# A change to a kernel

A Trainium2 kernel in raw Bass. Each change is traced through the code before it is run; then its result is given, and at the end why.

## The inputs

From the reference program:

~~~python
kernel_name = 'mk_decoder_postln_d1_seqx_r8_329ef3'
~~~

The reference program's inputs, by name, type and shape:

~~~text
x: float32 [4, 256, 256]
ctx_1024: float32 [4, 256, 128]
L0_attn_Wq: float32 [256, 256]
L0_attn_bq: float32 [256]
L0_attn_Wk: float32 [256, 256]
L0_attn_bk: float32 [256]
L0_attn_Wv: float32 [256, 256]
L0_attn_bv: float32 [256]
L0_attn_Wo: float32 [256, 256]
L0_attn_bo: float32 [256]
L0_attn_Wi: float32 [256, 1]
L0_attn_bi: float32 [1]
L0_xattn_in_proj_w: float32 [256, 128]
L0_xattn_conv_w: float32 [256, 4]
L0_xattn_conv_b: float32 [256]
L0_xattn_x_proj_w: float32 [40, 256]
L0_xattn_dt_proj_w: float32 [256, 8]
L0_xattn_dt_proj_b: float32 [256]
L0_xattn_A_log: float32 [256, 16]
L0_xattn_D: float32 [256]
L0_ffn_router_w: float32 [256, 8]
L0_ffn_router_b: float32 [8]
L0_ffn_expert_w: float32 [8, 256, 256]
L0_ffn_expert_b: float32 [8, 256]
L0_ffn_out_w: float32 [256, 256]
L0_ffn_out_b: float32 [256]
~~~

## The kernel

This version passes the check below. Parts that the changes do not touch are left out, as marked.

~~~python
from contextlib import ExitStack
import numpy as np
import concourse.bass as bass
from concourse import mybir
F32 = mybir.dt.float32
F32R = mybir.dt.float32r
BF16 = mybir.dt.bfloat16
ALU = mybir.AluOpType
ACT = mybir.ActivationFunctionType
AX = mybir.AxisListType
P = 128
B, S, H = 4, 256, 256
DC = 128
TOK = B * S
NT = TOK // P
HC = H // P
NH, HD = 16, 16
HPC = P // HD
TIDX = max(1, int(S * 0.2))
MINTOK = 32
SLOTS = 52
PAIRS = NH // 2
UNUSED = 12
SC = 2 * SLOTS
NS, TAPS, DR = 16, 4, 8
E = 8
HALF = TOK // 2
HT = NT // 2
NPAIR = NS // 2
ITER = 2 * NPAIR
EPS = 1e-5
LAG = 2
MOE0 = NPAIR + LAG + 2
PER_ITER = 2
DIRECT = MOE0
UNITS = HT * E // 2
TURN_AFTER = {17: 2, 20: 3, 22: 4, 25: 5, 29: 6}
PROJ_AFTER = {18: 2, 21: 3, 23: 4, 26: 5, 30: 6}
RESIDUAL_AFTER = {17: 2, 20: 3, 23: 4, 26: 5, 30: 6}
NORM_AFTER = {18: 2, 22: 3, 24: 4, 27: 5, 31: 6}
BIAS = 64
A_INP, A_CW, A_CB, A_XP, A_DTB, A_AL, A_D, A_END = np.cumsum([0, H, 2 * TAPS, 2, 2 * P, 2, 2 * NS, 2]).tolist()
C_ID, C_WI, C_BQ, C_BI, C_M8, C_IOTA, C_TRI, C_VM, C_VD, C_TR8, C_ON2, C_END = np.cumsum(
    [0, P, 2 * P, 2, 1, HPC, SLOTS, 2 * S, 2, 2, E * E, P]).tolist()
def decoder_layer(nc, ctxT, pkA, dtpT, pkC, xT, x, wq, wk, wv, wo, rows, headones, sel, bo, ob, ew, rw, ow, eb, rb, out):
    with ExitStack() as ctx:
        def sb(name, shape, dt=F32):
            return ctx.enter_context(nc.sbuf_tensor(name, shape, dt))
        def psum(name, shape):
            return ctx.enter_context(nc.psum_tensor(name, shape, F32))
        def sem(name):
            return ctx.enter_context(nc.semaphore(name))
        psS = psum("psS", [P, 4, 512])
        psB = psum("psB", [P, 512])
        psA = psum("psA", [P, 3, 512])
# ... lines 56 to 83 left out
        ident = c[:, C_ID:C_ID + P]
# ... lines 85 to 103 left out
        s_eb = du[BIAS:P, :, :].rearrange("p e t -> p (e t)")
        psm = sb("psm", [P, 2, 512])
        r1 = dtl = psm[:, :, :].rearrange("p e l -> p (e l)")
        impc = sb("impc", [P, NT])
        junk = sb("junk", [P, S])
# ... lines 109 to 117 left out
        QT = sb("QT", [P, HC, TOK])
# ... lines 119 to 121 left out
        Vbd = sb("Vbd", [SC, B * PAIRS, 2, HD + 1])
        mx = sb("mx", [P, NH])
        mTn = sb("mTn", [NH, P], F32R)
        Pm = sb("Pm", [P, PAIRS, SC])
        s_dtpT = Pm[:, 0:3, :].rearrange("p j s -> p (j s)")[:, 0:H]
        s_ho = Pm[0:NH, :, :].rearrange("p (m j) s -> p m (j s)", m=HC)
        PT = sb("PT", [SC, PAIRS, P])
        s_rows = PT[0:1, 0:4, :].rearrange("p (i j) t -> p i (j t)", i=2)
        rden = sb("rden", [P, NH])
        On = junk
        OT = sb("OT", [P, HC, P])
# ... lines 133 to 153 left out
        cT = OT
        names = ["ctxT", "pkA", "dtpT", "pkC", "xT", "x", "wq", "wk", "wv", "wo", "rows", "ho", "sel", "bo", "ob",
                 "rw", "rb", "ow", "eb"]
        L = {n: sem("ld_" + n) for n in names}
        inproj_mm, xc_ok, th_ok, u_ok, xdbl_mm = sem("inproj_mm"), sem("xc_ok"), sem("th_ok"), sem("u_ok"), sem("xdbl_mm")
        part1_ok, dtl_ok, rest_ok, part2_ok, bc_ok = (sem(n) for n in ("part1_ok", "dtl_ok", "rest_ok", "part2_ok", "bc_ok"))
        dt_mm, spm_ok, spe_ok, spl_ok, delta_ok, du_ok = (sem(n) for n in ("dt_mm", "spm_ok", "spe_ok", "spl_ok", "delta_ok", "du_ok"))
        aexp_ok, aneg_ok, diag_ok, prep_ok = (sem(n) for n in ("aexp_ok", "aneg_ok", "diag_ok", "prep_ok"))
        imp_mm, imp_ok, impc_mm, onehot_ok, qt_mm, qt_ok = (sem(n) for n in ("imp_mm", "imp_ok", "impc_mm", "onehot_ok", "qt_mm", "qt_ok"))
        xsel_mm, xs_ok, kt_mm, v_mm, bdk_ok, vbd_ok, ho_ok = (sem(n) for n in ("xsel_mm", "xs_ok", "kt_mm", "v_mm", "bdk_ok", "vbd_ok", "ho_ok"))
        score_mm, max_ok, mT_mm, mTn_ok, shift_mm, probs_ok, pT_mm, pT_ok, av_mm, on_ok, oT_mm, oT_ok, wo_mm = (
            sem(n) for n in ("score_mm", "max_ok", "mT_mm", "mTn_ok", "shift_mm", "probs_ok", "pT_mm", "pT_ok", "av_mm",
                             "on_ok", "oT_mm", "oT_ok", "wo_mm"))
        xb_ok, y1_ok, mv1_ok, rs1_ok, x1_ok, zt_ok, z_ok = (sem(n) for n in ("xb_ok", "y1_ok", "mv1_ok", "rs1_ok", "x1_ok", "zt_ok", "z_ok"))
        b_mm, bb_ok, c_mm, dA_ok, dBu_ok, scan_ok, prod_ok, sum_mm = (
            sem(n) for n in ("b_mm", "bb_ok", "c_mm", "dA_ok", "dBu_ok", "scan_ok", "prod_ok", "sum_mm"))
        ysum_ok, yg_ok, yT_mm, y2_ok, rs2_ok, x2_ok, x2T_mm, x2h_ok, x2l_ok, x2b_ok = (
            sem(n) for n in ("ysum_ok", "yg_ok", "yT_mm", "y2_ok", "rs2_ok", "x2_ok", "x2T_mm", "x2h_ok", "x2l_ok", "x2b_ok"))
        hi_ok, lo_ok, rt_mm, lg_ok, ls_ok, le_ok, gate_ok = (sem(n) for n in ("hi_ok", "lo_ok", "rt_mm", "lg_ok", "ls_ok", "le_ok", "gate_ok"))
        ex_mm, ge_ok, mix_ok, cT_mm, cT_ok, ow_mm, y3_ok, rs3_ok, fin_ok = (
            sem(n) for n in ("ex_mm", "ge_ok", "mix_ok", "cT_mm", "cT_ok", "ow_mm", "y3_ok", "rs3_ok", "fin_ok"))
        mv2_ok, mv3_ok, ewh_ok, ewl_ok, ebh_ok, ebl_ok, top_ok = (
            sem(n) for n in ("mv2_ok", "mv3_ok", "ewh_ok", "ewl_ok", "ebh_ok", "ebl_ok", "top_ok"))
        lgT_ok, lgt_mm, nm_ok, count_ok = (sem(n) for n in ("lgT_ok", "lgt_mm", "nm_ok", "count_ok"))
        stats_ok, stats2_ok, rden_ok = sem("stats_ok"), sem("stats2_ok"), sem("rden_ok")
        psm_ok = [sem(f"psm{e}_ok") for e in range(2)]
        ew_ld = [sem(f"ld_ew{q}") for q in range(4)]
        dve_step, pool_step, stored = sem("dve_step"), sem("pool_step"), sem("stored")
        X4 = [psS[:, 2 * e:2 * e + 2, :].rearrange("p n (b l) -> p (n b) l", b=2) for e in range(2)]
        yps = [psS[:, e, :] for e in range(2)]
        def turned(t):
            return (psA if t < HT else psS)[:, (t % HT) // 2, (t % 2) * H:(t % 2 + 1) * H]
        def pair_end(t):
            return t - t % 2 + 2
        def router_bank(hb):
            return psA[:, 2, :] if hb == 0 else psS[:, 2, :]
        def expert_bank(i):
            return psA[:, i % 2, :] if i < UNITS else (psS[:, 3, :], psA[:, 0, :], psA[:, 1, :], psS[:, 2, :])[i % 4]
# ... lines 192 to 195 left out
        def _(sp):
# ... lines 197 to 201 left out
            for dst, src, n in ((s_eb, eb, "eb"), (s_x[:], x, "x"), (s_wk[:], wk, "wk"), (s_wv[:], wv, "wv"),
                                (s_wo[:], wo, "wo")):
                sp.dma_start(dst, src).then_inc(L[n], 16)
            sp.wait_ge(qt_mm, 4)
# ... lines 206 to 211 left out
        def _(pe):
            def in_proj(e):
                for n in range(2):
                    mm = pe.matmul(psS[:, 2 * e + n, :], a[:, A_INP + e * P:A_INP + (e + 1) * P],
                                   s_ctxT[:, n * 512:(n + 1) * 512], start=True, stop=True)
                mm.then_inc(inproj_mm, 1)
            def importance(n):
                dst = psB[:, :] if n == 0 else psA[:, 0, :]
                for k in range(HC):
                    mm = pe.matmul(dst, c[:, C_WI + k * P:C_WI + (k + 1) * P], s_xT[:, k, n * 512:(n + 1) * 512],
                                   start=k == 0, stop=k == HC - 1)
                mm.then_inc(imp_mm, 1)
            def queries(i):
                m, n = i // 2, i % 2
                if i >= 2:
                    pe.wait_ge(qt_ok, i - 1)
                if i == 1:
                    pe.wait_ge(imp_ok, 2)
                for k in range(HC):
                    mm = pe.matmul(psA[:, 2 if n == 0 else 0, :], s_wq[:, k, m * P:(m + 1) * P],
                                   s_xT[:, k, n * 512:(n + 1) * 512], start=k == 0, stop=k == HC - 1)
                mm.then_inc(qt_mm, 1)
            def x_proj(e):
                pe.wait_ge(u_ok, e + 1)
                if e == 0:
                    pe.wait_ge(xc_ok, 1)
                for n in range(2):
                    mm = pe.matmul(psS[:, n, :], a[:, A_XP + e * P:A_XP + (e + 1) * P], u[:, e, n * 512:(n + 1) * 512],
                                   start=e == 0, stop=e == 1)
                    if e == 1:
                        mm.then_inc(xdbl_mm, 1)
            def delta_proj(e):
                for n in range(2):
                    bank = 2 + n if e == 0 else n
                    mm = pe.matmul(psS[:, bank, :], s_dtpT[32:32 + DR, e * P:(e + 1) * P],
                                   dtl[32:32 + DR, n * 512:(n + 1) * 512], start=True, stop=True)
                mm.then_inc(dt_mm, 1)
            def bcast_b(k, j):
                hb, n = k // NPAIR, 2 * (k % NPAIR) + j
                if 2 * k + j >= 1:
                    pe.wait_ge(bb_ok, 2 * k + j)
                pe.matmul(psB[:, :], s_sel[:, n, :], stack[:, hb * 512:(hb + 1) * 512],
                          start=True, stop=True).then_inc(b_mm, 1)
            def bcast_c(k):
                hb, p = k // NPAIR, k % NPAIR
                if k >= 1:
                    pe.wait_ge(prod_ok, 2 * k)
                for j in range(2):
                    mm = pe.matmul(psS[:, 2 + j, :], s_sel[:, NS + 2 * p + j, :], stack[:, hb * 512:(hb + 1) * 512],
                                   start=True, stop=True)
                mm.then_inc(c_mm, 1)
            def skip_sum(hb):
                for e in range(2):
                    if hb == 1:
                        pe.wait_ge(ysum_ok, e + 1)
                    pe.matmul(yps[e], diagD[:, e, :], u[:, e, hb * 512:(hb + 1) * 512], start=True, stop=False)
            def state_sum(k, e):
                pe.wait_ge(psm_ok[e], k + 1)
                pe.matmul(yps[e], ident, psm[:, e, :], start=False, stop=k % NPAIR == NPAIR - 1).then_inc(sum_mm, 1)
            def direct_sum(k):
                pe.wait_ge(prod_ok, 2 * k + 1)
                for j in range(2):
                    mm = pe.matmul(yps[0], ident, hs[:, 0, j * 512:(j + 1) * 512], start=False,
                                   stop=k % NPAIR == NPAIR - 1 and j == 1)
                mm.then_inc(sum_mm, 1)
            def scores(un):
                b, t = un // 2, un
                if un >= 1:
                    pe.wait_ge(pT_ok, un)
                for m in range(HC):
                    mm = pe.matmul(psA[:, m, 0:HPC * SLOTS], QT[:, m, t * P:(t + 1) * P],
                                   bdK[:, m * B + b, :, :], start=True, stop=True)
                mm.then_inc(score_mm, 1)
            def max_turn(un):
                pe.wait_ge(max_ok, un + 1)
                if un >= 2:
                    pe.wait_ge(oT_ok, un - 1)
                pe.transpose(psA[0:NH, 2, 0:P], mx[:, :], ident).then_inc(mT_mm, 1)
            def shift(un):
                pe.wait_ge(mTn_ok, un + 1)
                for m in range(HC):
                    mm = pe.matmul(psA[:, m, 0:HPC * SLOTS], mTn[:, :], ho_r[:, m, :], start=False, stop=True,
                                   skip_group_check=True)
                mm.then_inc(shift_mm, 1)
            def probs_turn(un):
                pe.wait_ge(probs_ok, un + 1)
                for j in range(PAIRS):
                    mm = pe.transpose(psA[0:SC, j // 4, (j % 4) * P:(j % 4 + 1) * P], Pm[:, j, :], ident)
                mm.then_inc(pT_mm, 1)
            def mix_values(un):
                pe.wait_ge(pT_ok, un + 1)
                if un >= 1:
                    pe.wait_ge(oT_ok, un)
                    pe.wait_ge(y1_ok, un)
                for j in range(PAIRS):
                    mm = pe.matmul(psA[:, 2, P + 34 * j:P + 34 * (j + 1)], PT[:, j, :],
                                   Vbd[:, (un // 2) * PAIRS + j, :, :], start=True, stop=True)
                mm.then_inc(av_mm, 1)
            def out_turn(un):
                pe.wait_ge(on_ok, un + 1)
                for m in range(HC):
                    mm = pe.transpose(psA[:, 2, m * P:(m + 1) * P], On[:, m * P:(m + 1) * P], ident)
                mm.then_inc(oT_mm, 1)
            def out_proj(un):
                pe.wait_ge(oT_ok, un + 1)
                for m in range(HC):
                    mm = pe.matmul(psA[:, 2, 256:512], OT[:, m, :], s_wo[:, m, :], start=m == 0, stop=m == HC - 1)
                mm.then_inc(wo_mm, 1)
# ... lines 320 to 330 left out
            for t in range(NT):
                mm = pe.transpose(psA[:, 1, t:t + 1], imp[0:1, t * P:(t + 1) * P], ident[0:1, 0:1])
            mm.then_inc(impc_mm, 1)
            queries(1)
# ... lines 335 to 343 left out
            pe.wait_ge(L["sel"], 16)
            bcast_b(0, 0)
            queries(3)
            bcast_b(0, 1)
            bcast_b(1, 0)
            bcast_b(1, 1)
            pe.wait_ge(onehot_ok, 1)
            pe.wait_ge(prep_ok, 1)
            pe.wait_ge(L["x"], 16)
            pe.wait_ge(qt_ok, 4)
            for k in range(HC):
                if k == 1:
                    pe.wait_ge(delta_ok, 1)
                    bcast_c(0)
                for b in range(B):
                    for q in range(2):
# ... lines 360 to 383 left out
            def values(b):
                dst = psA[0:SC, b // 2, (b % 2) * H:(b % 2 + 1) * H]
                for k in range(HC):
                    pe.matmul(dst, xs[:, k, b, :, :], s_wv[:, k, :], start=k == 0, stop=False)
                pe.matmul(dst, occ[:, b, :, :], s_rows[0:1, 1, :], start=False, stop=True).then_inc(v_mm, 1)
            values(0)
            def y_turns(hb):
                pe.wait_ge(yg_ok, 2 * (hb + 1))
                if hb == 0:
                    pe.wait_ge(pT_ok, NT)
                else:
                    pe.wait_ge(ysum_ok, 4)
                for t in range(hb * HT, (hb + 1) * HT):
                    b, q = t // 2, t % 2
                    for e in range(2):
                        mm = pe.transpose(turned(t)[:, e * P:(e + 1) * P],
                                          yg[:, e, (b % 2) * S + q * P:(b % 2) * S + (q + 1) * P], ident)
                    mm.then_inc(yT_mm, 1)
            def x2_turn(t):
                pe.wait_ge(x2_ok, t + 1)
                pe.wait_ge(y2_ok, pair_end(t))
                for m in range(HC):
                    mm = pe.transpose(turned(t)[:, m * P:(m + 1) * P], x2[:, t, m * P:(m + 1) * P], ident)
                mm.then_inc(x2T_mm, 1)
            def router(hb):
                if hb == 0:
                    pe.wait_ge(hi_ok, 1)
                    pe.wait_ge(lo_ok, 1)
                    pe.wait_ge(y1_ok, NT)
                else:
                    pe.wait_ge(prod_ok, 2 * ITER)
                pe.wait_ge(x2l_ok, HT * (hb + 1))
                i = 0
                for m in range(HC):
                    for xx in (x2h[hb], x2l[hb]):
                        for ww in (rw_hi, rw_lo):
                            i += 1
                            mm = pe.matmul(router_bank(hb)[0:E, :], ww[:, m, :], xx[:, :, m, :], start=i == 1, stop=i == 4 * HC)
                mm.then_inc(rt_mm, 1)
            def router_turn(hb):
                pe.wait_ge(lgT_ok, hb + 1)
                for t in range(HT):
                    mm = pe.transpose(router_bank(hb)[:, t * E:(t + 1) * E], lgT[:, t * P:(t + 1) * P], ident[0:E, 0:E])
                mm.then_inc(lgt_mm, 1)
            def expert_pair(i):
                t, q = i // (E // 2), i % (E // 2)
                if i == 0:
                    pe.wait_ge(ebl_ok, 1)
                    pe.wait_ge(x2l_ok, HT)
                elif 2 <= i < UNITS:
                    pe.wait_ge(ge_ok, i - 1)
                elif UNITS <= i < UNITS + 4:
                    pe.wait_ge(ge_ok, UNITS)
                    pe.wait_ge(prod_ok, 2 * ITER)
                    if i == UNITS + 3:
                        pe.wait_ge(lg_ok, 2)
                elif i >= UNITS + 4:
                    pe.wait_ge(ge_ok, i - 3)
                cols = slice(q * 512, (q + 1) * 512)
                dst = expert_bank(i)
                pe.matmul(dst, ones2r[:, :], eb_st[:, cols], start=True, stop=False)
                for m in range(HC):
                    pe.matmul(dst, x2h[t // HT][:, t % HT, m, :], ew_hi[:, m, cols], start=False, stop=False)
                    pe.matmul(dst, x2h[t // HT][:, t % HT, m, :], ew_lo[:, m, cols], start=False, stop=False)
                    mm = pe.matmul(dst, x2l[t // HT][:, t % HT, m, :], ew_hi[:, m, cols], start=False, stop=m == HC - 1)
                mm.then_inc(ex_mm, 1)
            def mixed_turn(t):
                pe.wait_ge(mix_ok, E * (t + 1))
                if t == 0:
                    pe.wait_ge(lg_ok, 1)
                if t >= 1:
                    pe.wait_ge(y3_ok, t)
                for m in range(HC):
                    mm = pe.transpose(psA[:, 2, m * P:(m + 1) * P], cmb[:, t % 2, m * P:(m + 1) * P], ident)
                mm.then_inc(cT_mm, 1)
            def mixed_proj(t):
                if t == 0:
                    pe.wait_ge(L["ow"], 16)
                pe.wait_ge(cT_ok, t + 1)
                if t >= 1:
                    pe.wait_ge(y3_ok, t)
                for m in range(HC):
                    mm = pe.matmul(psA[:, 2, H:2 * H], cT[:, m, :], s_ow[:, m, :], start=m == 0, stop=m == HC - 1)
                mm.then_inc(ow_mm, 1)
            for k in range(ITER):
                first, second = k - LAG, k - LAG - 1
                if first >= 2 and first < NT:
                    scores(first)
                if 1 <= k <= DIRECT:
                    state_sum(k - 1, 0)
                if first == 0:
                    pe.wait_ge(bdk_ok, 1)
                    pe.wait_ge(vbd_ok, 1)
                    pe.wait_ge(ho_ok, 1)
                if first in (0, 1):
                    scores(first)
                if 1 <= k < ITER - 2:
                    bcast_b(k + 2, 0)
                if 0 <= first < NT:
                    max_turn(first)
                if k >= 1:
                    state_sum(k - 1, 1)
                if k == 1:
                    values(1)
                if 0 <= first < NT:
                    shift(first)
                if 0 <= second < NT:
                    mix_values(second)
                if k >= MOE0:
                    expert_pair(PER_ITER * (k - MOE0))
                if k >= DIRECT:
                    direct_sum(k)
                if k == MOE0 - 1:
                    for t in range(HT):
                        x2_turn(t)
                if 1 <= k < ITER - 2:
                    bcast_b(k + 2, 1)
                if 0 <= first < NT:
                    probs_turn(first)
                if second == 0:
                    pe.wait_ge(L["wo"], 16)
                if 0 <= second < NT:
                    out_turn(second)
                    out_proj(second)
                if k == NPAIR:
                    skip_sum(1)
                if k == MOE0 - 2:
                    y_turns(0)
                if k == MOE0 + 3:
                    mixed_turn(0)
                if k >= MOE0:
                    expert_pair(PER_ITER * (k - MOE0) + 1)
                if k == 1:
                    values(2)
                if 1 <= k < ITER - 1:
                    bcast_c(k + 1)
                if k == 1:
                    values(3)
                if k == MOE0 + 3:
                    mixed_proj(0)
                if k == MOE0 - 1:
                    router(0)
                    router_turn(0)
            state_sum(ITER - 1, 1)
            expert_pair(8)
            expert_pair(9)
            y_turns(1)
            mixed_turn(1)
            expert_pair(10)
            mixed_proj(1)
            expert_pair(11)
            for t in range(HT, NT):
                x2_turn(t)
# ... lines 537 to 551 left out
        def _(act):
# ... lines 553 to 555 left out
            def exps(k, e):
                hb, p = k // NPAIR, k % NPAIR
                act.wait_ge(aneg_ok, 1)
                if k >= 1:
                    act.wait_ge(scan_ok, 2 * (k - 1) + e + 1)
                for j in range(2):
                    o = dA[:, e, j, :, 1:]
                    i = delta[:, e, hb * 512:(hb + 1) * 512].rearrange("p (b l) -> p b l", b=2)[:, :, 1:]
                    x_ = act.activation(o, i, ACT.Exp, scale=aneg[:, e * NS + 2 * p + j:e * NS + 2 * p + j + 1])
                x_.then_inc(dA_ok, 1)
            def copy_b(k, j):
                act.wait_ge(b_mm, 2 * k + j + 1)
                if k >= 2:
                    act.wait_ge(dBu_ok, 2 * (k - 1))
                act.copy(Bb[:, k % 2, j * 512:(j + 1) * 512], psB[:, :]).then_inc(bb_ok, 1)
            def weight_high(q):
                act.wait_ge(ew_ld[q], 16)
                act.copy(ew_hi[:, q // 2, (q % 2) * TOK:(q % 2 + 1) * TOK], ew_in[q]).then_inc(ewh_ok, 1)
            def bias_high():
                act.wait_ge(L["eb"], 16)
                act.copy(eb_st[:, :], s_eb).then_inc(ebh_ok, 1)
            def router_high():
                act.wait_ge(L["rw"], 16)
                act.copy(rw_hi[:, :, :], s_rw[:, :, :])
                act.copy(ones2r[:, :], ones2[:, :]).then_inc(hi_ok, 1)
# ... lines 581 to 588 left out
            def copy_q(i):
                m, n = i // 2, i % 2
                act.wait_ge(qt_mm, i + 1)
                act.activation(QT[:, m, n * 512:(n + 1) * 512], psA[:, 2 if n == 0 else 0, :], ACT.Identity,
                               bias=c[:, C_BQ + m:C_BQ + m + 1]).then_inc(qt_ok, 1)
# ... lines 594 to 616 left out
            for e in range(2):
                act.wait_ge(spe_ok, e + 1)
                act.activation(spm[:, e, :], spe[:, e, :], ACT.Ln, bias=onescol[:, 0:1]).then_inc(spl_ok, 1)
            copy_b(0, 0)
            copy_q(3)
            copy_b(0, 1)
            copy_b(1, 0)
            act.wait_ge(L["ho"], 16)
            act.wait_ge(dt_mm, 2)
# ... lines 626 to 630 left out
            exps(0, 1)
            copy_b(1, 1)
            act.wait_ge(xsel_mm, 1)
            act.wait_ge(spl_ok, 2)
            sel_in = psA[:, 1, 0:HC * B * SLOTS].rearrange("p (k b s) -> p k b s", k=HC, s=SLOTS)
            for d in range(2):
                act.copy(xs[:, :, :, d, :], sel_in)
                act.copy(occ[:, :, d, :], psA[0:1, 0, 0:B * SLOTS].rearrange("p (b s) -> p b s", s=SLOTS)).then_inc(xs_ok, 1)
            def block_keys():
                act.wait_ge(kt_mm, 1)
                for h in range(HPC):
                    i = act.activation(bdK[:, :, h, :], psA[:, 2, 0:HC * B * SLOTS].rearrange("p (g s) -> p g s", s=SLOTS),
                                       ACT.Copy, scale=c[:, C_M8 + h:C_M8 + h + 1])
                i.then_inc(bdk_ok, 1)
            def norm1(t):
                act.wait_ge(nm_ok, t + 1)
                act.activation(x1[:, t, :], x1[:, t, :], ACT.Identity, scale=rs1[:, t:t + 1], bias=nm1[:, t:t + 1]
                               ).then_inc(x1_ok, 1)
            def copy_sums(hb):
                for e in range(2):
                    act.wait_ge(sum_mm, 2 * (NPAIR * (hb + 1) - 1) + e + 1)
                    if hb == 1:
                        act.wait_ge(yg_ok, e + 1)
                    act.copy(ysum[:, e, :], yps[e]).then_inc(ysum_ok, 1)
            def gate_tanh(t):
                act.wait_ge(x1_ok, t + 1)
                act.activation(zt[:, t, :], x1[:, t, :], ACT.Tanh, scale=0.5).then_inc(zt_ok, 1)
            def x2_high(t):
                act.wait_ge(x2T_mm, pair_end(t))
                act.copy(x2h[t // HT][:, t % HT, :, :].rearrange("p m t -> p (m t)"), turned(t)).then_inc(x2h_ok, 1)
            def copy_logits(hb):
                if hb == 0:
                    act.wait_ge(L["rb"], 16)
                else:
                    act.wait_ge(lgt_mm, 1)
                act.wait_ge(rt_mm, hb + 1)
                act.activation(lgT, router_bank(hb)[0:E, :], ACT.Identity, bias=s_rb[:, 0:1]).then_inc(lgT_ok, 1)
            def gate_exp(hb):
                act.wait_ge(ls_ok, hb + 1)
                act.activation(le[:, :, :], ls[:, :, :], ACT.Exp).then_inc(le_ok, 1)
            def gelu(i):
                act.wait_ge(ex_mm, i + 1)
                if i >= 4:
                    act.wait_ge(mix_ok, 2 * (i - 3))
                act.activation(ge[:, i % 4, :], expert_bank(i), ACT.Gelu_apprx_tanh).then_inc(ge_ok, 1)
            def copy_mixed(t):
                act.wait_ge(cT_mm, t + 1)
                if t >= 1:
                    act.wait_ge(ow_mm, t)
                act.copy(cT[:, :, :].rearrange("p m t -> p (m t)"), psA[:, 2, 0:H]).then_inc(cT_ok, 1)
            for k in range(ITER):
                first, second = k - LAG, k - LAG - 1
                if k + 1 < ITER:
                    exps(k + 1, 0)
                if 1 <= k < ITER - 2:
                    copy_b(k + 2, 0)
                if k + 1 < ITER:
                    exps(k + 1, 1)
                if k == 0:
                    copy_b(2, 0)
                if k == 1:
                    block_keys()
                if 0 <= first < NT:
                    act.wait_ge(mT_mm, first + 1)
                    if first >= 1:
                        act.wait_ge(shift_mm, first)
                    act.mul(mTn[:, :], psA[0:NH, 2, 0:P], -1.0).then_inc(mTn_ok, 1)
                if k == MOE0:
                    gate_exp(0)
                if k == MOE0 - 1:
                    for t in range(HT):
                        x2_high(t)
                if 0 <= first < NT:
                    act.wait_ge(shift_mm, first + 1)
                    if first >= 1:
                        act.wait_ge(pT_mm, first)
                    act.activation(Pm[:, :, :].rearrange("p (m j) s -> p m (j s)", m=HC), psA[:, 0:2, 0:HPC * SLOTS],
                                   ACT.Exp, scale=float(HD) ** -0.5).then_inc(probs_ok, 1)
                if k == NPAIR:
                    copy_sums(0)
                if k + 2 < ITER:
                    copy_b(k + 2, 1)
                if 0 <= first < NT:
                    act.wait_ge(pT_mm, first + 1)
                    if first >= 1:
                        act.wait_ge(av_mm, first)
                    act.copy(PT[:, :, :].rearrange("p (m j) s -> p m (j s)", m=2), psA[0:SC, 0:2, :]).then_inc(pT_ok, 1)
                if 0 <= second < NT:
                    act.wait_ge(oT_mm, second + 1)
                    if second >= 1:
                        act.wait_ge(wo_mm, second)
                    act.copy(OT[:, :, :].rearrange("p m t -> p (m t)"), psA[:, 2, 0:256]).then_inc(oT_ok, 1)
                if 0 <= k - LAG - 2 < NT:
                    norm1(k - LAG - 2)
                    gate_tanh(k - LAG - 2)
                if k == MOE0 - 1:
                    copy_logits(0)
                if k == MOE0 + 3:
                    copy_mixed(0)
                if k == MOE0:
                    act.wait_ge(qt_mm, 4)
                if k >= MOE0:
                    for j in range(PER_ITER):
                        gelu(PER_ITER * (k - MOE0) + j)
            copy_sums(1)
            gelu(8)
# ... lines 737 to 754 left out
        def _(dve):
            steps = [0]
            def link(ins):
                steps[0] += 1
                ins.then_inc(dve_step, 1)
                dve.wait_ge(dve_step, steps[0])
# ... lines 761 to 771 left out
            def silu(e):
                dve.wait_ge(th_ok, e + 1)
                dve.scalar_tensor_tensor(u[:, e, :], th[:, e, :], 1.0, xc[:, e, :], ALU.add, ALU.mult).then_inc(u_ok, 1)
# ... lines 775 to 787 left out
            def delta_in(e):
                return psS[:, 2 if e == 0 else 0:4 if e == 0 else 2, :].rearrange("p n l -> p (n l)")
# ... lines 790 to 805 left out
            def clamped(e):
                dve.wait_ge(dt_mm, e + 1)
                dve.tensor_scalar(spm[:, e, :], delta_in(e), a[:, A_DTB + e:A_DTB + e + 1], 40.0, ALU.add,
                                  ALU.min).then_inc(spm_ok, 1)
# ... lines 810 to 820 left out
            for e in range(2):
                i = dve.tensor_scalar(diagD[:, e, :], ident, a[:, A_D + e:A_D + e + 1], None, ALU.mult)
            i.then_inc(diag_ok, 1)
            link(dve.tensor_tensor(rank[:, :], gtc[:, :], eqc[:, :], ALU.add))
# ... lines 825 to 838 left out
            def block_values():
                dve.wait_ge(v_mm, B)
                for g in range(2):
                    dve.tensor_tensor(Vbd[:, g * 2 * PAIRS:(g + 1) * 2 * PAIRS, :, 0:HD],
                                      psA[0:SC, g, :].rearrange("p (g h d) -> p g h d", h=2, d=HD),
                                      c[0:SC, C_VM:C_VM + 2].unsqueeze(1).unsqueeze(3).to_broadcast([SC, 2 * PAIRS, 2, HD]),
                                      ALU.mult)
                dve.tensor_copy(Vbd[:, :, :, HD:HD + 1],
                                c[0:SC, C_VD:C_VD + 2].unsqueeze(1).unsqueeze(3).to_broadcast([SC, B * PAIRS, 2, 1])
                                ).then_inc(vbd_ok, 1)
            def scan(k, e):
                dve.wait_ge(dA_ok, 2 * k + e + 1)
                dve.wait_ge(dBu_ok, 2 * k + e + 1)
                if k >= 1 and (e == 1 or k <= DIRECT):
                    dve.wait_ge(psm_ok[e], k)
                if k > DIRECT and e == 0:
                    dve.wait_ge(sum_mm, 2 * k - 1)
                dve.tensor_tensor_scan(hs[:, e, :], dA[:, e, :, :, :].rearrange("p j b l -> p (j b l)"), dBu[:, e, :],
                                       0.0, ALU.mult, ALU.add).then_inc(scan_ok, 1)
            def times_c(k, e):
                dve.wait_ge(c_mm, k + 1)
                dve.wait_ge(scan_ok, 2 * k + e + 1)
                dve.tensor_tensor(hs[:, e, :], hs[:, e, :], cps.rearrange("p n l -> p (n l)"), ALU.mult).then_inc(prod_ok, 1)
            def add_pair(k):
                dve.wait_ge(prod_ok, 2 * k + 1)
                if k >= 1:
                    dve.wait_ge(sum_mm, 2 * (k - 1) + 1)
                dve.tensor_tensor(psm[:, 0, :], hs[:, 0, 0:512], hs[:, 0, 512:1024], ALU.add).then_inc(psm_ok[0], 1)
            def score_max(un):
                dve.wait_ge(score_mm, un + 1)
                if un >= 1:
                    dve.wait_ge(mT_mm, un)
                dve.tensor_reduce(mx[:, :].rearrange("p (m h) -> p m h", m=HC),
                                  psA[:, 0:2, 0:HPC * SLOTS].rearrange("p m (h s) -> p m h s", s=SLOTS), AX.X, ALU.max
                                  ).then_inc(max_ok, 1)
            def attention_sums(un):
                dve.wait_ge(av_mm, un + 1)
                if un >= 1:
                    dve.wait_ge(oT_mm, un)
                if un + 1 < NT:
                    dve.wait_ge(mTn_ok, un + 2)
                o = psA[:, 2, P:P + NH * (HD + 1)].rearrange("p (h d) -> p h d", d=HD + 1)
                dve.reciprocal(rden[:, :].unsqueeze(2), o[:, :, HD:HD + 1]).then_inc(rden_ok, 1)
            def normalise(un):
                dve.wait_ge(rden_ok, un + 1)
                o = psA[:, 2, P:P + NH * (HD + 1)].rearrange("p (h d) -> p h d", d=HD + 1)
                dve.tensor_tensor(On[:, :].rearrange("p (h d) -> p h d", d=HD), o[:, :, 0:HD],
                                  rden[:, :].unsqueeze(2).to_broadcast([P, NH, HD]), ALU.mult).then_inc(on_ok, 1)
            def moments(y, mv, done):
                link(dve.bn_stats(st[:, :], y))
                dve.bn_aggr(mv, st[:, :]).then_inc(done, 1)
            def residual1(t):
                dve.wait_ge(wo_mm, t + 1)
                dve.wait_ge(xb_ok, t + 1)
                dve.tensor_tensor(x1[:, t, :], psA[:, 2, 256:512], xb[:, t, :], ALU.add).then_inc(y1_ok, 1)
            def stats1(t):
                dve.wait_ge(y1_ok, t + 1)
                dve.bn_stats(st[:, :], x1[:, t, :]).then_inc(stats_ok, 1)
            def moments1(t):
                dve.wait_ge(stats_ok, t + 1)
                dve.bn_aggr(mv1[:, t, :], st[:, :]).then_inc(mv1_ok, 1)
            def gate_z(t):
                dve.wait_ge(zt_ok, t + 1)
                dve.scalar_tensor_tensor(zt[:, t, :], zt[:, t, :], 1.0, x1[:, t, :], ALU.add, ALU.mult).then_inc(z_ok, 1)
            def gated(hb, e):
                dve.wait_ge(ysum_ok, 2 * hb + e + 1)
                dve.wait_ge(z_ok, 4 * (hb + 1))
                if hb == 1:
                    dve.wait_ge(yT_mm, HT)
                dve.scalar_tensor_tensor(yg[:, e, :].rearrange("p (b l) -> p b l", b=2),
                                         ysum[:, e, :].rearrange("p (b l) -> p b l", b=2), 0.5,
                                         zt[:, :, :].rearrange("p (b e) l -> p b e l", e=2)[:, 2 * hb:2 * hb + 2, e, :],
                                         ALU.mult, ALU.mult).then_inc(yg_ok, 1)
# ... lines 912 to 922 left out
            def norm2(t):
                dve.wait_ge(rs2_ok, t + 1)
                dve.tensor_scalar(x2[:, t, :], x2[:, t, :], mv2[:, t, 0:1], rs2[:, t:t + 1], ALU.subtract,
                                  ALU.mult).then_inc(x2_ok, 1)
            def x2_low(t):
                dve.wait_ge(x2h_ok, pair_end(t))
                dve.tensor_tensor(x2l[t // HT][:, t % HT, :, :].rearrange("p m t -> p (m t)"), turned(t),
                                  x2h[t // HT][:, t % HT, :, :].rearrange("p m t -> p (m t)").bitcast(F32), ALU.subtract
                                  ).then_inc(x2l_ok, 1)
# ... lines 932 to 947 left out
            def gate_weights(hb):
                dve.wait_ge(le_ok, hb + 1)
                dve.wait_ge(top_ok, hb + 1)
                link(dve.tensor_tensor(le[:, :, :], le[:, :, :], rk8[:, :, :], ALU.mult))
                link(dve.tensor_reduce(gs[:, :], le[:, :, :], AX.X, ALU.add))
                link(dve.reciprocal(gr[:, :], gs[:, :]))
                link(dve.tensor_tensor(gates[:, hb * HT:(hb + 1) * HT, :], le[:, :, :],
                                       gr[:, :].unsqueeze(2).to_broadcast([P, HT, E]), ALU.mult))
            def mix_part(i, h):
                t, q = i // (E // 2), i % (E // 2)
                o, x_ = cmb[:, t % 2, :], 2 * q + h
                if x_ == 0 and t >= 2:
                    dve.wait_ge(cT_mm, t - 1)
                if h == 0:
                    dve.wait_ge(ge_ok, i + 1)
                if x_ > 0:
                    dve.wait_ge(mix_ok, 2 * i + h)
                g, src = gates[:, t, x_:x_ + 1], ge[:, i % 4, h * H:(h + 1) * H]
                if x_ == 0:
                    dve.tensor_scalar(o, src, g, None, ALU.mult).then_inc(mix_ok, 1)
                else:
                    dve.scalar_tensor_tensor(o, src, g, o, ALU.mult, ALU.add).then_inc(mix_ok, 1)
            def mix(i):
                mix_part(i, 0)
                mix_part(i, 1)
            def residual3(t):
                dve.wait_ge(ow_mm, t + 1)
                dve.wait_ge(x2b_ok, t // HT + 1)
                dve.tensor_tensor(y3[:, t % 2, :], psA[:, 2, H:2 * H], x2b[:, t, :], ALU.add).then_inc(y3_ok, 1)
                dve.wait_ge(y3_ok, t + 1)
                moments(y3[:, t % 2, :], mv3[:, t, :], mv3_ok)
            def norm3(t):
                dve.wait_ge(rs3_ok, t + 1)
                dve.tensor_scalar(fin[:, t, :], y3[:, t % 2, :], mv3[:, t, 0:1], rs3[:, t:t + 1], ALU.subtract,
                                  ALU.mult).then_inc(fin_ok, 1)
            for k in range(ITER):
                first, second = k - LAG, k - LAG - 1
                scan(k, 0)
                scan(k, 1)
                if 0 <= k - LAG - 2 < NT:
                    residual1(k - LAG - 2)
                if first == 0:
                    block_values()
                if 2 <= first < NT:
                    score_max(first)
                if 0 <= k - LAG - 2 < NT:
                    stats1(k - LAG - 2)
                if k == MOE0 - 1:
                    for t in range(HT):
                        norm2(t)
                times_c(k, 0)
                if 0 <= k - LAG - 2 < NT:
                    moments1(k - LAG - 2)
                if k > MOE0:
                    mix_part(PER_ITER * (k - MOE0 - 1), 0)
                times_c(k, 1)
                if first in (0, 1):
                    score_max(first)
                if k == MOE0:
                    gate_ranks(0)
                if k > MOE0:
                    mix_part(PER_ITER * (k - MOE0 - 1), 1)
                    mix(PER_ITER * (k - MOE0 - 1) + 1)
                if k < DIRECT:
                    add_pair(k)
                if 0 <= second < NT:
                    attention_sums(second)
                if 0 <= k - LAG - 3 < NT:
                    gate_z(k - LAG - 3)
                if 0 <= second < NT:
                    normalise(second)
                if k == NPAIR:
                    gated(0, 0)
                    gated(0, 1)
                if k == MOE0 - 2:
                    residuals2(0)
                if k == MOE0 - 1:
                    for t in range(HT):
                        x2_low(t)
                if k == MOE0:
                    gate_weights(0)
            mix(6)
# ... lines 1030 to 1060 left out
        def _(pool):
            steps = [0]
            def link(ins):
                steps[0] += 1
                ins.then_inc(pool_step, 1)
                pool.wait_ge(pool_step, steps[0])
            def rstd(mv, ve, rs, t, done, ready, n=1):
                pool.wait_ge(ready, t + n)
                link(pool.tensor_scalar(ve[:, t:t + n], mv[:, t:t + n, 1], EPS, 1.0, ALU.add, ALU.mult))
                pool.tensor_tensor(rs[:, t:t + n], ve[:, t:t + n], mhalf[:, t:t + n], ALU.pow).then_inc(done, n)
            def add_bias(hb):
                pool.wait_ge(x2_ok, HT * (hb + 1))
                pool.wait_ge(L["ob"], 16)
                pool.tensor_tensor(x2b[:, hb * HT:(hb + 1) * HT, :], x2[:, hb * HT:(hb + 1) * HT, :],
                                   s_ob[:, :].unsqueeze(1).to_broadcast([P, HT, H]), ALU.add).then_inc(x2b_ok, 1)
            def add_pair(k):
                pool.wait_ge(prod_ok, 2 * k + 2)
                if k >= 1:
                    pool.wait_ge(sum_mm, 2 * k)
                pool.tensor_tensor(psm[:, 1, :], hs[:, 1, 0:512], hs[:, 1, 512:1024], ALU.add).then_inc(psm_ok[1], 1)
            for e in range(2):
                pool.memset(dA[:, e, :, :, 0:1], 0.0)
            pool.memset(mhalf[:, :], -0.5)
            pool.memset(onescol[:, :], 1.0).then_inc(prep_ok, 1)
            pool.wait_ge(prep_ok, 1)
            for q in range(4):
                pool.wait_ge(ewh_ok, q + 1)
                part = slice((q % 2) * TOK, (q % 2 + 1) * TOK)
# ... lines 1089 to 1096 left out
            pool.wait_ge(L["bo"], 16)
            for k in range(ITER):
                hb = k // NPAIR
                for e in range(2):
                    pool.wait_ge(du_ok, e + 1)
                    pool.wait_ge(bb_ok, 2 * k + 2)
                    if k >= 1:
                        pool.wait_ge(scan_ok, 2 * (k - 1) + e + 1)
                    pool.tensor_tensor(dBu[:, e, :].rearrange("p (j l) -> p j l", j=2),
                                       Bb[:, k % 2, :].rearrange("p (j l) -> p j l", j=2),
                                       du[:, e, hb * 512:(hb + 1) * 512].unsqueeze(1).to_broadcast([P, 2, 512]),
                                       ALU.mult).then_inc(dBu_ok, 1)
                    if e == 1 and 0 <= k - LAG - 3 < NT:
                        t = k - LAG - 3
                        rstd(mv1, ve1, rs1, t, rs1_ok, mv1_ok)
                        pool.wait_ge(rs1_ok, t + 1)
# ... lines 1113 to 1116 left out
                if 1 <= k <= NT:
                    pool.wait_ge(xsel_mm, 1)
                    pool.tensor_tensor(xb[:, k - 1, :], s_x[:, k - 1, :], s_bo[:, :], ALU.add).then_inc(xb_ok, 1)
                if k == MOE0 - 1:
                    rstd(mv2, ve2, rs2, 0, rs2_ok, mv2_ok, HT)
                if k == MOE0 + 1:
                    add_bias(0)
            add_pair(ITER - 1)
            rstd(mv3, ve3, rs3, 0, rs3_ok, mv3_ok)
            rstd(mv2, ve2, rs2, HT, rs2_ok, mv2_ok, HT)
# ... lines 1127 to 1129 left out
def constants():
# ... lines 1131 to 1140 left out
    ones2[[BIAS, BIAS + 32]] = 1
    headones = np.zeros((NH, HC, HPC, SLOTS), np.float32)
    for h in range(NH):
        headones[h, h // HPC, h % HPC] = 1
    sel = np.zeros((P, 2 * NS, P), np.float32)
    for r in range(2 * NS):
        for first in (0, 64, 96):
            sel[first + r, r] = 1
    return np.eye(P, dtype=np.float32), mask8, iota, tri, own, own * weight[:, None], tri8, ones2, headones.reshape(NH, HC, -1), sel
def chunked(w):
    return np.ascontiguousarray(w.reshape(2, P, -1).transpose(1, 0, 2))
def kernel(**inputs):
# ... lines 1153 to 1156 left out
    at, xa, ff = ({k[len(p):]: v for k, v in g.items() if k.startswith(p)} for p in ("L0_attn_", "L0_xattn_", "L0_ffn_"))
    ident, mask8, iota, tri, own, weight, tri8, ones2, headones, sel = constants()
    x = g["x"].reshape(TOK, H)
    def flat(v):
        return chunked(v).reshape(P, -1)
# ... lines 1162 to 1182 left out
    for name, v in arrays.items():
        v = np.ascontiguousarray(v)
        feed["in_" + name] = v
        args.append(nc.dram_tensor("in_" + name, v.shape, mybir.dt.from_np(v.dtype), kind="ExternalInput").ap())
    out = nc.dram_tensor("out", (B, S, H), F32, kind="ExternalOutput").ap()
# ... lines 1188 to 1191 left out
~~~

## The check

Each version is built for the chip and then run in the instruction-level simulator with its race detector on. The run must end, and the outputs must be finite and agree with the reference within bounds. A version can fail by a data race, a semaphore race, a deadlock, NaN or inf, wrong values, a read of memory that it has not written, or a refusal by the build. The simulator fills memory that was never written with NaN and refuses most reads of bytes that still belong to an earlier tile. The race detector takes semaphore waits and drains, with what follows from them, as order. Queue order serves between TensorE's matmuls and transposes, except in the row-tile case below; on another engine it does not order a compute instruction's write after an earlier compute instruction's read, whatever the distance. It also counts as data races, when nothing orders them, two engines on one PSUM bank and 32-partition quadrant, reads included; two matmuls from different row tiles of one tiling mode into one bank and quadrant; and two Pool instructions in which different Q7 cores both read or both write the same 16 partitions, the cores being counted from each operand's start partition. A wait on an engine's compute instruction covers its earlier compute instructions. Most reads of SBUF or PSUM bytes last written under another tensor's name are refused, padding included.

## Change 1, to the kernel above

~~~diff
--- before.py
+++ after.py
@@ -165,8 +165,9 @@
             sem(n) for n in ("score_mm", "max_ok", "mT_mm", "mTn_ok", "shift_mm", "probs_ok", "pT_mm", "pT_ok", "av_mm",
                              "on_ok", "oT_mm", "oT_ok", "wo_mm"))
         xb_ok, y1_ok, mv1_ok, rs1_ok, x1_ok, zt_ok, z_ok = (sem(n) for n in ("xb_ok", "y1_ok", "mv1_ok", "rs1_ok", "x1_ok", "zt_ok", "z_ok"))
-        b_mm, bb_ok, c_mm, dA_ok, dBu_ok, scan_ok, prod_ok, sum_mm = (
-            sem(n) for n in ("b_mm", "bb_ok", "c_mm", "dA_ok", "dBu_ok", "scan_ok", "prod_ok", "sum_mm"))
+        b_mm, bb_ok, c_mm, dA_ok, dBu_ok, scan_ok, prod_ok = (
+            sem(n) for n in ("b_mm", "bb_ok", "c_mm", "dA_ok", "dBu_ok", "scan_ok", "prod_ok"))
+        sum_mm = [sem(f"sum{e}_mm") for e in range(2)]
         ysum_ok, yg_ok, yT_mm, y2_ok, rs2_ok, x2_ok, x2T_mm, x2h_ok, x2l_ok, x2b_ok = (
             sem(n) for n in ("ysum_ok", "yg_ok", "yT_mm", "y2_ok", "rs2_ok", "x2_ok", "x2T_mm", "x2h_ok", "x2l_ok", "x2b_ok"))
         hi_ok, lo_ok, rt_mm, lg_ok, ls_ok, le_ok, gate_ok = (sem(n) for n in ("hi_ok", "lo_ok", "rt_mm", "lg_ok", "ls_ok", "le_ok", "gate_ok"))
@@ -267,13 +268,13 @@
                     pe.matmul(yps[e], diagD[:, e, :], u[:, e, hb * 512:(hb + 1) * 512], start=True, stop=False)
             def state_sum(k, e):
                 pe.wait_ge(psm_ok[e], k + 1)
-                pe.matmul(yps[e], ident, psm[:, e, :], start=False, stop=k % NPAIR == NPAIR - 1).then_inc(sum_mm, 1)
+                pe.matmul(yps[e], ident, psm[:, e, :], start=False, stop=k % NPAIR == NPAIR - 1).then_inc(sum_mm[e], 1)
             def direct_sum(k):
                 pe.wait_ge(prod_ok, 2 * k + 1)
                 for j in range(2):
                     mm = pe.matmul(yps[0], ident, hs[:, 0, j * 512:(j + 1) * 512], start=False,
                                    stop=k % NPAIR == NPAIR - 1 and j == 1)
-                mm.then_inc(sum_mm, 1)
+                mm.then_inc(sum_mm[0], 1)
             def scores(un):
                 b, t = un // 2, un
                 if un >= 1:
@@ -466,9 +467,9 @@
                     mm = pe.matmul(psA[:, 2, H:2 * H], cT[:, m, :], s_ow[:, m, :], start=m == 0, stop=m == HC - 1)
                 mm.then_inc(ow_mm, 1)
             for k in range(ITER):
-                first, second = k - LAG, k - LAG - 1
-                if first >= 2 and first < NT:
-                    scores(first)
+                first, second, last = k - LAG, k - LAG - 1, k - LAG - 2
+                if 1 <= k < ITER - 2:
+                    bcast_b(k + 2, 0)
                 if 1 <= k <= DIRECT:
                     state_sum(k - 1, 0)
                 if first == 0:
@@ -477,18 +478,20 @@
                     pe.wait_ge(ho_ok, 1)
                 if first in (0, 1):
                     scores(first)
-                if 1 <= k < ITER - 2:
-                    bcast_b(k + 2, 0)
                 if 0 <= first < NT:
                     max_turn(first)
-                if k >= 1:
-                    state_sum(k - 1, 1)
+                if last == 0:
+                    pe.wait_ge(L["wo"], 16)
+                if 0 <= last < NT:
+                    out_proj(last)
                 if k == 1:
                     values(1)
                 if 0 <= first < NT:
                     shift(first)
                 if 0 <= second < NT:
                     mix_values(second)
+                if 1 <= k < ITER - 2:
+                    bcast_b(k + 2, 1)
                 if k >= MOE0:
                     expert_pair(PER_ITER * (k - MOE0))
                 if k >= DIRECT:
@@ -496,17 +499,18 @@
                 if k == MOE0 - 1:
                     for t in range(HT):
                         x2_turn(t)
-                if 1 <= k < ITER - 2:
-                    bcast_b(k + 2, 1)
                 if 0 <= first < NT:
                     probs_turn(first)
-                if second == 0:
-                    pe.wait_ge(L["wo"], 16)
                 if 0 <= second < NT:
                     out_turn(second)
-                    out_proj(second)
+                if 1 <= k < ITER - 1:
+                    bcast_c(k + 1)
                 if k == NPAIR:
                     skip_sum(1)
+                if k < MOE0:
+                    state_sum(k, 1)
+                if 2 <= first + 1 < NT:
+                    scores(first + 1)
                 if k == MOE0 - 2:
                     y_turns(0)
                 if k == MOE0 + 3:
@@ -515,16 +519,14 @@
                     expert_pair(PER_ITER * (k - MOE0) + 1)
                 if k == 1:
                     values(2)
-                if 1 <= k < ITER - 1:
-                    bcast_c(k + 1)
-                if k == 1:
                     values(3)
                 if k == MOE0 + 3:
                     mixed_proj(0)
                 if k == MOE0 - 1:
                     router(0)
                     router_turn(0)
-            state_sum(ITER - 1, 1)
+                if k >= MOE0:
+                    state_sum(k, 1)
             expert_pair(8)
             expert_pair(9)
             y_turns(1)
@@ -648,7 +650,7 @@
                                ).then_inc(x1_ok, 1)
             def copy_sums(hb):
                 for e in range(2):
-                    act.wait_ge(sum_mm, 2 * (NPAIR * (hb + 1) - 1) + e + 1)
+                    act.wait_ge(sum_mm[e], NPAIR * (hb + 1))
                     if hb == 1:
                         act.wait_ge(yg_ok, e + 1)
                     act.copy(ysum[:, e, :], yps[e]).then_inc(ysum_ok, 1)
@@ -668,6 +670,11 @@
             def gate_exp(hb):
                 act.wait_ge(ls_ok, hb + 1)
                 act.activation(le[:, :, :], ls[:, :, :], ACT.Exp).then_inc(le_ok, 1)
+            def negate_max(un):
+                act.wait_ge(mT_mm, un + 1)
+                if un >= 1:
+                    act.wait_ge(shift_mm, un)
+                act.mul(mTn[:, :], psA[0:NH, 2, 0:P], -1.0).then_inc(mTn_ok, 1)
             def gelu(i):
                 act.wait_ge(ex_mm, i + 1)
                 if i >= 4:
@@ -684,22 +691,23 @@
                     exps(k + 1, 0)
                 if 1 <= k < ITER - 2:
                     copy_b(k + 2, 0)
+                if k == 1:
+                    block_keys()
+                if 0 <= first < NT and first not in (0, 1):
+                    negate_max(first)
                 if k + 1 < ITER:
                     exps(k + 1, 1)
                 if k == 0:
                     copy_b(2, 0)
-                if k == 1:
-                    block_keys()
-                if 0 <= first < NT:
-                    act.wait_ge(mT_mm, first + 1)
-                    if first >= 1:
-                        act.wait_ge(shift_mm, first)
-                    act.mul(mTn[:, :], psA[0:NH, 2, 0:P], -1.0).then_inc(mTn_ok, 1)
+                if first in (0, 1):
+                    negate_max(first)
                 if k == MOE0:
                     gate_exp(0)
                 if k == MOE0 - 1:
                     for t in range(HT):
                         x2_high(t)
+                if k + 2 < ITER:
+                    copy_b(k + 2, 1)
                 if 0 <= first < NT:
                     act.wait_ge(shift_mm, first + 1)
                     if first >= 1:
@@ -708,8 +716,6 @@
                                    ACT.Exp, scale=float(HD) ** -0.5).then_inc(probs_ok, 1)
                 if k == NPAIR:
                     copy_sums(0)
-                if k + 2 < ITER:
-                    copy_b(k + 2, 1)
                 if 0 <= first < NT:
                     act.wait_ge(pT_mm, first + 1)
                     if first >= 1:
@@ -852,7 +858,7 @@
                 if k >= 1 and (e == 1 or k <= DIRECT):
                     dve.wait_ge(psm_ok[e], k)
                 if k > DIRECT and e == 0:
-                    dve.wait_ge(sum_mm, 2 * k - 1)
+                    dve.wait_ge(sum_mm[0], k)
                 dve.tensor_tensor_scan(hs[:, e, :], dA[:, e, :, :, :].rearrange("p j b l -> p (j b l)"), dBu[:, e, :],
                                        0.0, ALU.mult, ALU.add).then_inc(scan_ok, 1)
             def times_c(k, e):
@@ -862,7 +868,7 @@
             def add_pair(k):
                 dve.wait_ge(prod_ok, 2 * k + 1)
                 if k >= 1:
-                    dve.wait_ge(sum_mm, 2 * (k - 1) + 1)
+                    dve.wait_ge(sum_mm[0], k)
                 dve.tensor_tensor(psm[:, 0, :], hs[:, 0, 0:512], hs[:, 0, 512:1024], ALU.add).then_inc(psm_ok[0], 1)
             def score_max(un):
                 dve.wait_ge(score_mm, un + 1)
@@ -984,23 +990,22 @@
                 first, second = k - LAG, k - LAG - 1
                 scan(k, 0)
                 scan(k, 1)
-                if 0 <= k - LAG - 2 < NT:
-                    residual1(k - LAG - 2)
                 if first == 0:
                     block_values()
                 if 2 <= first < NT:
                     score_max(first)
-                if 0 <= k - LAG - 2 < NT:
-                    stats1(k - LAG - 2)
                 if k == MOE0 - 1:
                     for t in range(HT):
                         norm2(t)
                 times_c(k, 0)
                 if 0 <= k - LAG - 2 < NT:
-                    moments1(k - LAG - 2)
+                    residual1(k - LAG - 2)
+                    stats1(k - LAG - 2)
                 if k > MOE0:
                     mix_part(PER_ITER * (k - MOE0 - 1), 0)
                 times_c(k, 1)
+                if 0 <= k - LAG - 2 < NT:
+                    moments1(k - LAG - 2)
                 if first in (0, 1):
                     score_max(first)
                 if k == MOE0:
@@ -1010,10 +1015,10 @@
                     mix(PER_ITER * (k - MOE0 - 1) + 1)
                 if k < DIRECT:
                     add_pair(k)
+                if 0 <= k - LAG - 3 < NT:
+                    gate_z(k - LAG - 3)
                 if 0 <= second < NT:
                     attention_sums(second)
-                if 0 <= k - LAG - 3 < NT:
-                    gate_z(k - LAG - 3)
                 if 0 <= second < NT:
                     normalise(second)
                 if k == NPAIR:
@@ -1076,7 +1081,7 @@
             def add_pair(k):
                 pool.wait_ge(prod_ok, 2 * k + 2)
                 if k >= 1:
-                    pool.wait_ge(sum_mm, 2 * k)
+                    pool.wait_ge(sum_mm[1], k)
                 pool.tensor_tensor(psm[:, 1, :], hs[:, 1, 0:512], hs[:, 1, 512:1024], ALU.add).then_inc(psm_ok[1], 1)
             for e in range(2):
                 pool.memset(dA[:, e, :, :, 0:1], 0.0)
~~~

### Trace

1. Hunks in order.
 - `sum_mm` becomes two semaphores, `sum0_mm` and `sum1_mm`.
 - `state_sum` increments `sum_mm[e]`; `direct_sum` increments `sum_mm[0]`.
 - PE loop: `bcast_b(k+2,0)` goes first; `scores(2..7)` move to the end of the previous trip; `state_sum(.,1)` moves from trip k+1 to trip k; `out_proj` moves from trip second to the next trip (`last`), just after `max_turn(first)`; `bcast_b(k+2,1)` and `bcast_c(k+1)` move up. Banks touched: psA 0-2, psB, psS.
 - `copy_sums` waits `sum_mm[e]`.
 - ACT: `negate_max` is a function, earlier for first >= 2; `block_keys` and `copy_b(k+2,1)` move up.
 - DVE: `scan` and `add_pair` wait `sum_mm[0]`; `residual1`, `stats1`, `moments1` move later; `gate_z` moves before `attention_sums`.
 - Pool: `add_pair` waits `sum_mm[1]`.

2. Semaphore counts. With ITER=16, NPAIR=8, DIRECT=12: `state_sum(k-1,0)` runs for k=1..12, giving 12 increments, and `direct_sum` for k=12..15 gives 4, so `sum_mm[0]` ends at 16. `state_sum(k,1)` runs for k=0..11 under `k < MOE0` and 12..15 under `k >= MOE0`, so `sum_mm[1]` ends at 16. `copy_sums(0)` waits 8 and `copy_sums(1)` waits 16: states 7 and 15. DVE `scan(13,0)` waits 13, which is `direct_sum(12)`. Pool `add_pair(k)` waits k, which is `state_sum(k-1,1)`. All counts match.

3. Does the accumulation into `yps[1]` cross the half boundary wrongly? At k=7 `state_sum(7,1)` closes half 0. At k=8 `skip_sum(1)` waits `ysum_ok` 1 and 2, then starts half 1, and `state_sum(8,1)` is printed after it. `state_sum(8,0)` follows at k=9. The order is kept.

4. Can trips 0 to 4 block? At k=0 PE waits `psm_ok[1]` 1 in `state_sum(0,1)`. Pool's in-loop call of `add_pair` is in left-out lines (1113 to 1116); its own waits are `prod_ok` 2, met by `times_c(0,1)`, whose `c_mm` 1 comes from `bcast_c(0)` before the loop. If that call follows Pool's `dBu` of the next trip, that needs `bb_ok` 4, from `copy_b(1,1)` before ACT's loop.
 At k=3, `scores(2)` waits `pT_ok` 2, set by ACT's PT copy of unit 1 after `probs_turn(1)`, issued earlier on PE. ACT's `copy_b(5,1)` needs `bcast_b(5,1)`, now before `probs_turn(1)`.
 At k=4, `mix_values(1)` waits `y1_ok` 1, from `residual1(0)`, which needs `wo_mm` 1 from `out_proj(0)`, earlier in the same PE trip, and follows `times_c(4,0)`, whose `c_mm` 5 is `bcast_c(4)` at k=3. `score_max(2)` before it needs `scores(2)`, issued at k=3. No cycle appears in these trips.

5. psA banks 0 and 1 with the earlier `scores`. `scores(2)` overwrites the turned probabilities only after `pT_ok` 2, so ACT has read them. `score_max(2)` waits `score_mm` 3. `shift(2)` follows `max_turn(2)`, which waits `max_ok` 3. These banks stay ordered.

6. psA bank 2 has four users: `max_turn` writes `psA[0:NH, 2, 0:P]`, `mix_values` writes columns 128 to 399, `out_turn` writes 0 to 255, and `out_proj` writes `psA[:, 2, 256:512]`. Readers of what these four write are ACT (`negate_max`, OT copy) and DVE (`attention_sums`, `normalise`, `residual1`). Columns are largely disjoint, but the Trainium skill's PSUM page states that two engines on one bank and quadrant at once collide even at disjoint columns, reads included.

7. Before the change, what came between `max_turn(first)` and the next PE write to bank 2? `state_sum(k-1,1)` (psS), perhaps `values(1)` (psA 0), then `shift(first)` with `pe.wait_ge(mTn_ok, un + 1)`. So `mix_values` wrote bank 2 only after ACT had finished reading it.

8. After the change, k=4 gives first=2, second=1, last=0. PE runs `max_turn(2)` (waits `max_ok` 3, `oT_ok` 1), then `pe.wait_ge(L["wo"], 16)`, then `out_proj(0)` with `pe.wait_ge(oT_ok, un + 1)`, i.e. 1, then `shift(2)` with `mTn_ok` 3. Only the last of these waits for `negate_max(2)`, and it comes after `out_proj(0)`.
 ACT runs `negate_max(2)`: waits `mT_mm` 3 and `shift_mm` 2, then reads `psA[0:NH, 2, 0:P]`, partitions 0 to 15, quadrant 0. `out_proj(0)` writes partitions 0 to 127 of the same bank.

9. Could some other wait order the two? For `out_proj(0)` after `negate_max(2)`: `oT_ok` 1 is raised by the OT copy in ACT's trip 3, before `negate_max(2)` in trip 4; `L["wo"]` is a load. Neither covers it. For `negate_max(2)` after `out_proj(0)`: `mT_mm` 3 is `max_turn(2)`, issued before `out_proj(0)`; `shift_mm` 2 is older. ACT's preceding waits in trip 4 are `aneg_ok`, `scan_ok`, `b_mm` 13 from `bcast_b(6,0)` at the head of the trip, and `dBu_ok`, none later than `max_turn(2)`. Nothing orders them. Moreover `mT_mm` frees ACT at the moment PE proceeds to `out_proj(0)`, so a real overlap is likely as well.

10. The same pair recurs for k=5..9, with `negate_max(3..7)` against `out_proj(1..5)`. A second pair: `residual1(0)` now follows `score_max(2)` and reads bank 2 after `wo_mm` 1, with no wait on `mTn_ok` 3, while `negate_max(2)` has no wait on `y1_ok`. That is DVE against ACT on quadrant 0, also unordered. Formerly `residual1` stood before `score_max` on DVE, so `max_ok` covered it for `max_turn`.
 With `residual1` now after `score_max`, could `max_turn(3)` at k=5 meet `residual1(0)`? No: `mix_values(1)` at k=4 waited `y1_ok` 1.

11. Remaining places. The OT copy of unit `second` waits `wo_mm` at `second`, met by `out_proj(last)` of the same trip, ahead of `out_turn(second)` on PE. The router's bank 2 write waits `y1_ok` 8, covering `residual1(7)` at k=11. `gate_z` before `attention_sums` touches only SBUF. No operand is new in kind, so the build has nothing new to refuse.

12. Forecast: the semaphore split and the shifted sums hold, and no deadlock precedes trip 4. First met should be the PSUM bank conflict at k=4 on psA bank 2, quadrant 0, between TensorE's `out_proj(0)` and ScalarE's `negate_max(2)`, unordered on every schedule; the `residual1(0)` pair ranks beside it. A data race is expected.

Verdict before the run: it fails with a data race (chance of passing: 4 in 100).

### Result

The version failed with a data race.

~~~text
PsumBankConflict: PSUM bank conflict (core 0): Activation READ(psA) and the earlier PE WRITE(psA) both use PSUM bank 7, partitions 0-31, and nothing orders them: the earlier instruction is PE instruction #148 and engine Activation is only synchronized with PE instructions through #146.
Prior Instruction I-303 :  PE Matmult out=[dt.float32@psA_set+1280:[[1536, 128], [1, 256]]] in=[dt.float32@s_wo_set+256:[[512, 128], [1, 256]], dt.float32@OT_set+128:[[256, 128], [1, 128]]] start_tensor_calc=False stop_tensor_calc=True tile_size=(128, 128) tile_position=(0, 0)  update:S[wo_mm]++1
Current Instruction I-1238 : ACT Activation wait:S[shift_mm]>=2 out=[dt.float32r@mTn_set:[[128, 16], [1, 128]]] in=[dt.float32@psA_set+1024:[[1536, 16], [1, 128]], 0, -1, 0] func=ActivationFunctionType.Identity  update:S[mTn_ok]++1
~~~

## Trying a fix

Steps 8 and 9 found this pair: I-303 is `out_proj(0)`, I-1238 `negate_max(2)`, on bank 7, which is `psA` bank 2. A `mTn_ok` wait inside `out_proj` supplies the missing order and, through `wo_mm`, also covers step 10's `residual1` pair; the count stops at `NT`.

~~~diff
--- before.py
+++ after.py
@@ -315,4 +315,5 @@
                 mm.then_inc(oT_mm, 1)
             def out_proj(un):
+                pe.wait_ge(mTn_ok, min(un + 3, NT))
                 pe.wait_ge(oT_ok, un + 1)
                 for m in range(HC):
~~~

In trip k, `out_proj(k - 4)` now waits for `negate_max(k - 2)`, and `residual1` follows through `wo_mm`. The count is 3 to 8, then 8 twice, never above the eight increments. The new blocking looks safe: ScalarE reaches `negate_max` after `bcast_b(k + 2, 0)` and `max_turn`, both issued earlier. Buffers shared in left-out lines, or a race hidden behind this first one, remain the main risk. Chance of passing: 84 in 100.

The patched version passed the check.

The run confirms that the missing order was the fault: with the wait the check passes, though the patched version was not run on a chip. It cures the fault and keeps the whole reordering. It gives up the overlap of `negate_max` with `out_proj` in trips 4 to 9. For `out_proj(6)` and `out_proj(7)` the wait adds nothing, since `shift(7)` had already waited for 8; the forecast's `negate_max(k - 2)` does not exist there.

## Why change 1 failed

The deciding rule is the Trainium skill's PSUM rule: two engines must not be on one bank and quadrant at once, even at disjoint columns, reads included. In the first kernel `shift` and its `pe.wait_ge(mTn_ok, un + 1)` stood between `max_turn` and the trip's first later write to that bank. A run on a chip could go wrong: the skill says such a collision raises an error and mostly gives the reader wrong data.

The trace in hindsight. The forecast was right. Steps 7 to 9 decided it: `mTn_ok` no longer stood between `max_turn` and the next bank 2 write.

Step 6 is false in "Columns are largely disjoint": `mix_values` (128 to 399) shares 144 columns with `out_proj` (256 to 511) and 128 with `out_turn` (0 to 255), which shares 128 with `max_turn`. Of the six pairs three are disjoint: `max_turn` with `mix_values`, `max_turn` with `out_proj`, whose columns are the blamed ones, and `out_turn` with `out_proj`. Its "four users" is also short: `queries`, the key projection that raises `kt_mm`, `router`, `router_turn`, `mixed_turn` and `mixed_proj` write that bank too, outside the attention units. In step 7, `values(1)` never falls after a `max_turn`: it runs at k=1, before the first one.

Step 4 rested partly on the left-out Pool call of `add_pair`. The first run stopped at the conflict and settled nothing later; the patched version ran to the end, so the moved lines bring no deadlock.

The second pair of step 10, `residual1(0)` against `negate_max(2)`, holds by the code, but no run reported it. In the patched version `wo_mm` orders it, because `out_proj(0)` itself now comes after `negate_max(2)`.

To carry over. When an access to PSUM moves across a wait, look for every access by another engine to the same bank and quadrant, disjoint columns or not, reads included. Then check that some chain of waits still orders each such pair, in either direction.
